# A change to a kernel

A Trainium2 kernel in raw Bass. Each change is traced through the code before it is run; then its result is given, and at the end why.

## The inputs

From the reference program:

~~~python
kernel_name = 'mk_hybrid_d1_jaxref_r8_bd9ab5'
~~~

The reference program's inputs, by name, type and shape:

~~~text
L0_attn_a_x: float32 [4, 1024, 256]
L0_attn_a_lora_start_indices: int32 [4]
L0_attn_a_Wq: float32 [256, 256]
L0_attn_a_Aq: float32 [4, 16, 256]
L0_attn_a_Bq: float32 [4, 256, 16]
L0_attn_a_Wk: float32 [256, 256]
L0_attn_a_Ak: float32 [4, 16, 256]
L0_attn_a_Bk: float32 [4, 256, 16]
L0_attn_a_Wv: float32 [256, 256]
L0_attn_a_Av: float32 [4, 16, 256]
L0_attn_a_Bv: float32 [4, 256, 16]
L0_attn_a_Wo: float32 [256, 256]
L0_attn_a_Ao: float32 [4, 16, 256]
L0_attn_a_Bo: float32 [4, 256, 16]
L0_attn_b_w_in: float32 [256, 1288]
L0_attn_b_conv_w: float32 [768, 4]
L0_attn_b_conv_b: float32 [768]
L0_attn_b_dt_bias: float32 [8]
L0_attn_b_A_log: float32 [8]
L0_attn_b_D: float32 [8]
L0_attn_b_norm_w: float32 [512]
L0_attn_b_w_out: float32 [512, 256]
L0_ffn_Wr: float32 [256, 4]
L0_ffn_br: float32 [4]
L0_ffn_Wg: float32 [4, 256, 1024]
L0_ffn_Wu: float32 [4, 256, 1024]
L0_ffn_Wd: float32 [4, 1024, 256]
~~~

## The kernel

This version passes the check below. Parts that the changes do not touch are left out, as marked.

~~~python
from contextlib import ExitStack
import numpy as np
import concourse.bass as bass
from concourse import mybir
F32 = mybir.dt.float32
F32R = mybir.dt.float32r
BF16 = mybir.dt.bfloat16
I32 = mybir.dt.int32
U32 = mybir.dt.uint32
ALU = mybir.AluOpType
ACT = mybir.ActivationFunctionType
AX = mybir.AxisListType.X
P = 128
BATCH, SEQ, D = 4, 1024, 256
DT = D // P
T = SEQ // P
NT = BATCH * T
HEADS, DH = 16, 16
# ... lines 19 to 21 left out
EXPERTS, FF = 4, 1024
SLOTS = NT + EXPERTS - 1
# ... lines 24 to 27 left out
IN_PROJ = 2 * INNER + 2 * STATE + MHEADS
# ... lines 29 to 43 left out
    def __init__(self, eng, sem, base=0):
        self.eng, self.sem, self.base, self.n = eng, sem, base, 0
    def __call__(self, ins, wait=True):
# ... lines 47 to 53 left out
    step(nc.vector.memset(var_eps, 0.0), wait=False)
# ... lines 55 to 59 left out
def attention(nc, X, C, A):
    HALF = T // 2
# ... lines 62 to 128 left out
    BANK = {e: i % BANKS for i, e in enumerate(entries)}
    BY_DVE = [e for e in entries if e[0] in ("lora", "out")]
    BY_ACT = [e for e in entries if e[0] in ("xt", "qk", "v", "max")]
    PIECES = [e for e in entries if e[0] != "chunk"]
# ... lines 133 to 140 left out
    with ExitStack() as held, ExitStack() as ctx:
        sems = Semaphores(nc, held)
        def sb(name, shape, dt=F32):
            return ctx.enter_context(nc.sbuf_tensor("a_" + name, shape, dt))
        def sem(name):
            return sems("a_" + name)
        ps_e = ctx.enter_context(nc.psum_tensor("a_ps_e", [P, 2, 2, 512], F32))
        ps_m = ctx.enter_context(nc.psum_tensor("a_ps_m", [P, BANKS, 512], F32))
# ... lines 149 to 167 left out
        mean_var = sb("mean_var", [P, NT, 2])
        var_eps = sb("var_eps", [P, NT])
        rstd = sb("rstd", [P, NT])
        xn = sb("xn", [P, HALF, D])
# ... lines 172 to 182 left out
        stats = C["stats"]
        scr = [nc.dram_tensor(f"a_scr_{n}", (2, HEADS // 2, 4, DH, SEQ), F32, kind="Internal").ap() for n in "qk"]
        sums_d = nc.dram_tensor("a_sums", (2, 2, 2, GROUP, 512), F32, kind="Internal").ap()
        w_in, x_in, tables_in = sem("w_in"), [sem(f"x_in{b}") for b in range(BATCH)], sem("tables_in")
        dve_step, pool_step, wt_ps, wt_sb, scr_ready, scr_filled = (
            sem(n) for n in ("dve_step", "pool_step", "wt_ps", "wt_sb", "scr_ready", "scr_filled"))
        var_ready, rstd_ready, picked_ready, selected, ones_ready = (
            sem(n) for n in ("var_ready", "rstd_ready", "picked_ready", "selected", "ones_ready"))
        xn_ready, piece_ps, piece_act, piece_dve = (
            sem(n) for n in ("xn_ready", "piece_ps", "piece_act", "piece_dve"))
# ... lines 193 to 204 left out
        def rows(r):
# ... lines 206 to 208 left out
        def _(sp):
# ... lines 210 to 234 left out
            def keep(blk, i):
                sp.wait_ge(low_ready, 4 * blk + i + 1)
                n, half = i % 2, i // 2
                to = scr[n][blk % 2, :, :, :, half * 512:(half + 1) * 512]
# ... lines 239 to 251 left out
            def divide(U, c):
                B = U // 2
# ... lines 254 to 288 left out
        def _(dve):
# ... lines 290 to 302 left out
            def moments(b):
                for t in range(b * T, (b + 1) * T):
                    step(nc.vector.bn_stats(stats[:, t], X[:, t]), wait=t + 1 == (b + 1) * T)
                for t in range(b * T, (b + 1) * T):
                    step(nc.vector.bn_aggr(mean_var[:, t], stats[:, t]), wait=t + 1 == (b + 1) * T)
                nc.vector.tensor_scalar(var_eps[:, b * T:(b + 1) * T], mean_var[:, b * T:(b + 1) * T, 1], LN_EPS, None,
                                        ALU.add).then_inc(var_ready, 1)
            def norm(b, t):
                if t == 0:
                    dve.wait_ge(rstd_ready, b + 1)
                if t == 0 and b >= 1:
                    dve.wait_ge(piece_ps, PIECE_NO["xt", b - 1, 3] + 1)
                if t == HALF:
                    dve.wait_ge(piece_ps, PIECE_NO["xt", b, 1] + 1)
                nc.vector.tensor_scalar(xn[:, t % HALF], X[:, b * T + t], mean_var[:, b * T + t, 0:1],
                                        rstd[:, b * T + t:b * T + t + 1], ALU.subtract, ALU.mult).then_inc(xn_ready, 1)
# ... lines 319 to 325 left out
            def add_out(b, i):
                e = "out", b, i
                dve.wait_ge(piece_ps, PIECE_NO[e] + 1)
                to = X[:, b * T + 2 * i:b * T + 2 * i + 2]
                nc.vector.tensor_tensor(to, to, ps_m[:, BANK[e]].rearrange("p (t d) -> p t d", t=2), ALU.add
                                        ).then_inc(piece_dve, 1)
            def maxima(k0, k1):
                for k in range(k0, k1):
                    p, (i, c, r) = k // NC, CHUNKS[k % NC]
                    bank, w = BANK["chunk", k], width(k)
# ... lines 336 to 394 left out
        def _(pool):
# ... lines 396 to 446 left out
            def scale(B, c):
# ... lines 448 to 510 left out
        def _(act):
            def evacuate(e):
                act.wait_ge(piece_ps, PIECE_NO[e] + 1)
                what, k, i = e[0], e[1], e[-1]
                bank = ps_m[:, BANK[e]]
                if what == "xt":
                    if k >= 1 and i == 0:
                        act.wait_ge(piece_ps, max(PIECE_NO["qk", 2 * k - 1, 3], PIECE_NO["v", k - 1, 3]) + 1)
                    nc.scalar.copy(x_t[:, i % 2, i // 2 * 512:i // 2 * 512 + 512], bank).then_inc(piece_act, 1)
                elif what == "qk":
                    if k >= 1:
                        act.wait_ge(low_ready, 4 * (k - 1) + i + 1)
                    nc.scalar.copy(raw[:, i], bank).then_inc(piece_act, 1)
                elif what == "v":
# ... lines 525 to 528 left out
                    to = vals[:, k % 2, 2 * i:2 * i + 2].rearrange("p t (h c) -> p t h c", c=17)[:, :, 0:HEADS, 0:DH]
                    nc.scalar.copy(to, bank.rearrange("p (t h d) -> p t h d", t=2, h=HEADS)).then_inc(piece_act, 1)
                else:
                    if k >= 2:
                        act.wait_ge(rows_in[(k - 2) % BUFS], 32 * ((k - 2) // BUFS + 1))
                    nc.scalar.copy(less_t[:, k % 2], bank[0:2 * T, 0:P]).then_inc(piece_act, 1)
            def round_high(blk, i):
# ... lines 536 to 540 left out
                nc.scalar.copy(high[:, i % 2].bitcast(F32R), raw[:, i]).then_inc(high_ready, 1)
            def take_sums(U, c):
# ... lines 543 to 546 left out
                nc.scalar.copy(acc[:, c], ps_a[:]).then_inc(acc_sb, 1)
# ... lines 548 to 555 left out
            for m in range(4):
                act.wait_ge(wt_ps, m + 1)
                nc.scalar.copy(w_t[:, m], ps_e[:, m // 2, m % 2, :].rearrange("p (t d) -> p t d", t=DT)).then_inc(wt_sb, 1)
            for m in range(4):
                act.wait_ge(wt_ps, 5 + m)
                nc.scalar.copy(b_t[:, m], ps_e[0:64, m // 2, m % 2, 0:D]).then_inc(wt_sb, 1)
# ... lines 562 to 593 left out
        def _(pe):
            ident = C["ident"]
            pe.wait_ge(w_in, 16 * 12)
# ... lines 597 to 618 left out
            def low_rank(b, m):
                bank = bank_of(("lora", b, m))
# ... lines 621 to 627 left out
            def turn_x(b, i):
                bank = bank_of(("xt", b, i))
                d, half = i % 2, i // 2
                pe.wait_ge(xn_ready, b * T + half * HALF + HALF)
# ... lines 632 to 634 left out
            def project(blk, i):
                bank = bank_of(("qk", blk, i))
# ... lines 637 to 643 left out
            def values(b, i):
                bank = bank_of(("v", b, i))
# ... lines 646 to 652 left out
            def project_out(b, i):
                bank = bank_of(("out", b, i))
# ... lines 655 to 662 left out
            def turn_less(p):
                bank = bank_of(("max", p))
                pe.wait_ge(less_ready, p + 1)
                nc.tensor.transpose(bank[0:2 * T, 0:P], less[:, p % 2], ident).then_inc(piece_ps, 1)
# ... lines 667 to 679 left out
            def scores(k):
                p, (i, c, r) = k // NC, CHUNKS[k % NC]
                bank = bank_of(("chunk", k))
                if k % NC == 0:
                    pe.wait_ge(pair_in[p % BUFS], 32 * (p // BUFS + 1))
                w = width(k)
                nc.tensor.matmul(bank[:, 0:w], q_st[rows(r), p % BUFS, i * P:(i + 1) * P],
                                 k_st[rows(r), p % BUFS, 512 * c:512 * c + w], start=True, stop=True).then_inc(score_ps, 1)
            def shifted(U, n):
# ... lines 689 to 737 left out
def routed_ffn(nc, X, C, F, name):
    FT = FF // P
    HALVES = 2
    PER = NT // HALVES
    XE = 4
    MARKS = 3
    with ExitStack() as held, ExitStack() as ctx:
        sems = Semaphores(nc, held)
        def sb(n, shape, dt=F32):
            return ctx.enter_context(nc.sbuf_tensor(name + n, shape, dt))
        def sem(n):
            return sems(name + n)
        ps_g = ctx.enter_context(nc.psum_tensor(name + "ps_g", [P, 2, 512], F32))
        ps_u = ctx.enter_context(nc.psum_tensor(name + "ps_u", [P, 2, 512], F32))
        ps_h = ctx.enter_context(nc.psum_tensor(name + "ps_h", [P, 2, 512], F32))
        ps_x = ctx.enter_context(nc.psum_tensor(name + "ps_x", [P, 512], F32))
        ps_y = ctx.enter_context(nc.psum_tensor(name + "ps_y", [P, 512], F32))
        w_gu = sb("w_gu", [P, EXPERTS, DT, 2, FF])
        w_hi = sb("w_hi", [P, EXPERTS, DT, 2 * FF], F32R)
        w_d = sb("w_d", [P, EXPERTS, FT, D])
        w_r = sb("w_r", [P, DT, 32])
        lanes = sb("lanes", [P, 1 + P])
        b_r = sb("b_r", [P, EXPERTS])
        mean_var = sb("mean_var", [P, NT, 2])
# ... lines 762 to 767 stand in the diff
        hot = sb("hot", [P, NT, EXPERTS])
        taken = sb("taken", [P, NT])
        hot_b = sb("hot_b", [P, NT, EXPERTS], BF16)
        before_b = sb("before_b", [P, P], BF16)
        ones_b = sb("ones_b", [P, P], BF16)
        ones = sb("ones", [P, NT])
        upto = sb("upto", [P, NT, EXPERTS])
        place = sb("place", [P, NT, EXPERTS])
# ... lines 776 to 780 left out
        part_w = sb("part_w", [P, 3, NT])
        part_b = sb("part_b", [P, 3, NT], BF16)
        owner = sb("owner", [P, 2, SLOTS])
        owner_i = sb("owner_i", [P, SLOTS], I32)
        marks = sb("marks", [P, 2, MARKS, SLOTS])
        token = sb("token", [P, SLOTS])
        token_i = sb("token_i", [P, SLOTS], U32)
        scale = sb("scale", [P, SLOTS])
        xe_stats = sb("xe_stats", [P, 2, 6])
        xe_mv = sb("xe_mv", [P, 2, 2])
        xe_ve = sb("xe_ve", [P, 2])
# ... lines 792 to 799 stand in the diff
            "p (t m s) -> p t m s", t=NT, m=2 * MARKS)
        gate, hid, hid_t = (flat[:, FF * k:FF * (k + 1)] for k in range(3))
        free = 2048 + NT * MARKS * SLOTS
        xe = flat[:, free:free + XE * D].rearrange("p (a d) -> p a d", a=XE)
        xe_n = flat[:, free + XE * D:free + (XE + 2) * D].rearrange("p (a d) -> p a d", a=2)
        rows = flat[:, free + (XE + 2) * D:free + (XE + 4) * D].rearrange("p (a d) -> p a d", a=2)
# ... lines 806 to 819 stand in the diff
            sem(n) for n in ("spread", "rs_ready", "xe_normed", "xe_ps", "xe_sb", "xe_split"))
        gate_ps, gate_sb, up_ps, hid_ready, ht_ps, ht_lo, ht_hi, y_ps, row_sb = (
            sem(n) for n in ("gate_ps", "gate_sb", "up_ps", "hid_ready", "ht_ps", "ht_lo", "ht_hi", "y_ps", "row_sb"))
        def fetches(k, n):
            return 16 * (F["turn"] * len(range(k, SLOTS, XE)) + len(range(k, n, XE)))
        def sends(k, n):
# ... lines 826 to 833 stand in the diff
        block = ctx.enter_context(nc.Block())
        @block.sync
        def _(sp):
            sp.wait_ge(cleared, 1)
# ... lines 838 to 849 stand in the diff
            if F["turn"] == 0:
                for k in range(2):
                    sp.wait_ge(sent[k], sends(k, SLOTS))
                back = y_rows.rearrange("(t p) d -> p t d", p=P)
                for b in range(BATCH):
                    sp.dma_start(X[:, b * T:(b + 1) * T], back[:, b * T:(b + 1) * T]).then_inc(returned[b], 16)
        @block.vector
# ... lines 857 to 862 stand in the diff
            def moments(b):
                for t in range(b * T, (b + 1) * T):
                    step(nc.vector.bn_stats(C["stats"][:, t], X[:, t]), wait=t + 1 == (b + 1) * T)
                for t in range(b * T, (b + 1) * T):
# ... lines 867 to 899 stand in the diff
            step(nc.vector.tensor_scalar(hot[:], logits[:], 0.0, None, ALU.is_equal))
            step(nc.vector.tensor_copy(taken[:], hot[:, :, 0]))
            for e in range(1, EXPERTS):
# ... lines 903 to 911 stand in the diff
                step(nc.vector.tensor_tensor_scan(upto[:, :, e], ones[:], totals[:, :, e], 0.0, ALU.mult, ALU.add),
                     wait=e + 1 == EXPERTS)
            step(nc.vector.tensor_tensor(place[:], upto[:], totals, ALU.subtract))
            step(nc.vector.tensor_tensor(place[:], place[:], ps_g[:, 0, 0:P].rearrange("p (t e) -> p t e", e=EXPERTS),
                                         ALU.add))
            step(nc.vector.tensor_tensor(over[:], upto[:, NT - 1, :].unsqueeze(2).to_broadcast([P, EXPERTS, NT]),
                                         C["tile_tokens"].unsqueeze(1).to_broadcast([P, EXPERTS, NT]), ALU.is_gt))
            step(nc.vector.tensor_reduce(tiles[:], over[:], AX, ALU.add))
# ... lines 920 to 932 left out
            dve.wait_ge(saved, 16 * BATCH)
            wide = [P, NT, SLOTS]
            step(nc.vector.tensor_tensor(at_slot[:, :, 0], slot[:].unsqueeze(2).to_broadcast(wide),
                                         C["slot_no"].unsqueeze(1).to_broadcast(wide), ALU.is_equal))
            step(nc.vector.tensor_tensor(at_slot[:, :, 1], at_slot[:, :, 0],
                                         C["tile_tokens"].unsqueeze(2).to_broadcast(wide), ALU.mult), wait=False)
            nc.vector.tensor_scalar(at_slot[:, :, 2], at_slot[:, :, 0], lanes[:, 0:1], None, ALU.mult).then_inc(slot_ready, 1)
            for q in range(4):
                some = slice(q * T, (q + 1) * T)
# ... lines 942 to 945 left out
            for e in range(2, EXPERTS):
                step(nc.vector.tensor_scalar(owner[:, 1, :], C["slot_no"], first[:, e:e + 1], None, ALU.is_ge))
                step(nc.vector.tensor_tensor(owner[:, 0, :], owner[:, 0, :], owner[:, 1, :], ALU.add))
            nc.vector.tensor_copy(owner_i[:], owner[:, 0, :]).then_inc(owner_ready, 1)
            dve.wait_ge(token_ps, 1)
            step(nc.vector.tensor_copy(marks[:, 0], ps_g[:, 0, 0:MARKS * SLOTS].rearrange("p (m s) -> p m s", m=MARKS)))
            step(nc.vector.tensor_scalar(token[:], marks[:, 0, 0], -float(NT * P), float(NT * P), ALU.mult, ALU.add))
# ... lines 953 to 969 stand in the diff
                step(nc.vector.bn_aggr(xe_mv[:, j % 2], xe_stats[:, j % 2]))
                nc.vector.tensor_scalar(xe_ve[:, j % 2:j % 2 + 1], xe_mv[:, j % 2, 1:2], LN_EPS, None, ALU.add
                                        ).then_inc(spread, 1)
            def center(j):
                dve.wait_ge(rs_ready, j + 1)
                if j >= 2:
                    dve.wait_ge(xe_ps, j - 1)
                nc.vector.tensor_scalar(xe_n[:, j % 2], xe[:, j % XE], xe_mv[:, j % 2, 0:1], xe_rs[:, j % 2:j % 2 + 1],
                                        ALU.subtract, ALU.mult).then_inc(xe_normed, 1)
            def take(j):
                dve.wait_ge(xe_ps, j + 1)
                nc.vector.tensor_copy(xe_hi[:], ps_x[:, 0:D]).then_inc(xe_sb, 1)
# ... lines 982 to 984 left out
            def combine(j):
                dve.wait_ge(up_ps, j + 1)
                dve.wait_ge(gate_sb, j + 1)
                nc.vector.tensor_tensor(hid, gate, ps_u[:].rearrange("p b f -> p (b f)"), ALU.mult
                                        ).then_inc(hid_ready, 1)
            def hidden(j):
                dve.wait_ge(ht_ps, j + 1)
                nc.vector.tensor_copy(hid_t[:, 0:512], ps_h[:, 0]).then_inc(ht_lo, 1)
            def result(j):
                dve.wait_ge(y_ps, j + 1)
                if j >= 2:
# ... lines 996 to 1014 stand in the diff
                if j >= 1:
                    result(j - 1)
                if j + 2 < SLOTS:
                    center(j + 2)
            result(SLOTS - 1)
            if F["turn"] == 0:
                for b in range(BATCH):
                    dve.wait_ge(returned[b], 16)
                    for t in range(b * T, (b + 1) * T):
                        last = nc.vector.bn_stats(C["stats"][:, t], X[:, t])
# ... lines 1025 to 1035 stand in the diff
                nc.gpsimd.indirect_dma_start(
                    out=xe[:, j % XE], out_offset=None, in_=x_rows,
                    in_offset=bass.IndirectOffsetOnAxis(ap=token_i[:, j:j + 1], axis=0),
                    bounds_check=NT * P - 1, oob_is_err=False).then_inc(fetched[j % XE], 16)
            def send(j):
                pool.wait_ge(row_sb, j + 1)
                nc.gpsimd.indirect_dma_start(
                    out=y_rows, out_offset=bass.IndirectOffsetOnAxis(ap=token_i[:, j:j + 1], axis=0),
                    in_=rows[:, j % 2], in_offset=None, bounds_check=NT * P - 1, oob_is_err=False
                    ).then_inc(sent[j % 2], 16)
            def root(j):
                pool.wait_ge(spread, j + 1)
                if j >= 2:
                    pool.wait_ge(xe_normed, j - 1)
                inverse_root(nc, xe_rs[:, j % 2:j % 2 + 1], xe_ve[:, j % 2:j % 2 + 1], C).then_inc(rs_ready, 1)
# ... lines 1051 to 1064 stand in the diff
                if j + 2 < SLOTS:
                    root(j + 2)
                if j >= 1:
                    send(j - 1)
                if j + 3 < SLOTS:
                    fetch(j + 3)
            send(SLOTS - 1)
            for k in range(2):
# ... lines 1073 to 1097 stand in the diff
                if j >= 1:
                    act.wait_ge(hid_ready, j)
                nc.scalar.activation(gate, ps_g[:].rearrange("p b f -> p (b f)"), ACT.Silu).then_inc(gate_sb, 1)
            def hidden(j):
                act.wait_ge(ht_ps, j + 1)
                nc.scalar.copy(hid_t[:, 512:1024], ps_h[:, 1]).then_inc(ht_hi, 1)
            for j in range(SLOTS):
                activate(j)
                hidden(j)
        @block.tensor
# ... lines 1108 to 1125 stand in the diff
                                                stop=(d == DT - 1), tile_position=(0, 32 * u))
# ... lines 1127 to 1143 stand in the diff
            pe.wait_ge(hot_ready, 1)
# ... lines 1145 to 1166 stand in the diff
                    pe.wait_ge(xe_split, j)
                for d in range(DT):
                    last = nc.tensor.transpose(ps_x[:, d * P:(d + 1) * P], xe_n[:, j % 2, d * P:(d + 1) * P], ident)
                last.then_inc(xe_ps, 1)
# ... lines 1171 to 1177 stand in the diff
                        high = w_hi[:, bass.ds(e, 1), :, col:col + 512]
                        low = w_gu[:, bass.ds(e, 1), :, k, c * 512:(c + 1) * 512].bitcast(F32R)
                        terms = [(xe_hi, high), (xe_hi, low), (xe_lo, high)]
                        for n, (x, w) in enumerate(terms):
                            if x is xe_lo and col == 0:
                                pe.wait_ge(xe_split, j + 1)
                            for d in range(DT):
                                last = nc.tensor.matmul(ps[:, c], x[:, d * P:(d + 1) * P],
                                                        w[:, :, d].rearrange("p a f -> p (a f)"),
                                                        start=(n == d == 0), stop=(n == len(terms) - 1 and d == DT - 1))
                    last.then_inc(done, 1)
            def down(j, e):
                pe.wait_ge(ht_lo, j + 1)
# ... lines 1191 to 1196 stand in the diff
                    last = nc.tensor.matmul(ps_y[:, 0:D], hid_t[:, f * P:(f + 1) * P],
                                            w_d[:, bass.ds(e, 1), f].rearrange("p a d -> p (a d)"), start=(f == 0),
                                            stop=(f == FT - 1))
                last.then_inc(y_ps, 1)
            def turn_hidden(j):
                pe.wait_ge(hid_ready, j + 1)
                for f in range(FT):
                    last = nc.tensor.transpose(ps_h[:, f // 4, (f % 4) * P:(f % 4 + 1) * P], hid[:, f * P:(f + 1) * P],
                                               ident)
                last.then_inc(ht_ps, 1)
            def expert_of(j):
                return pe.value_load(owner_i[0:1, j:j + 1], min_val=0, max_val=EXPERTS - 1)
# ... lines 1209 to 1214 stand in the diff
                    turn(j + 1)
                turn_hidden(j)
            down(SLOTS - 1, expert_of(SLOTS - 1))
        ctx.close()
        sems.clear(name)
def mamba(nc, X, C, M):
    ZT = INNER // P
    with ExitStack() as ctx:
        def sb(n, shape, dt=F32):
            return ctx.enter_context(nc.sbuf_tensor("m_" + n, shape, dt))
        def sem(n):
            return C["sems"]("m_" + n)
        def ps(n, banks=1):
            return ctx.enter_context(nc.psum_tensor("m_ps_" + n, [P, banks, 512], F32))
        ps_r, ps_t, ps_b, ps_y, ps_o, ps_s, ps_z = ps("r", 2), ps("t"), ps("b"), ps("y"), ps("o"), ps("s"), ps("z")
        w_in = sb("w_in", [P, DT, IN_PROJ])
# ... lines 1231 to 1240 left out
        mean_var = sb("mean_var", [P, NT, 2])
        var_eps = sb("var_eps", [P, NT])
        rstd = sb("rstd", [P, NT])
        xn = sb("xn", [P, 2, D])
        xn_t = sb("xn_t", [P, DT, SEQ])
# ... lines 1246 to 1270 left out
        loaded, fixed, step_done, act_fixed, stats_ready, rstd_ready, stats_step = (
            sem(n) for n in ("loaded", "fixed", "step_done", "act_fixed", "stats_ready", "rstd_ready", "stats_step"))
        xn_ready, xn_added, xt_ps, xt_sb, conv_ps, pre_ready, conv_ready, xbc_ready = (
            sem(n) for n in ("xn_ready", "xn_added", "xt_ps", "xt_sb", "conv_ps", "pre_ready", "conv_ready", "xbc_ready"))
        z_ps, z_ready, dt_ps, dt_step, dt_exp, dta_ready, sums_ps, sums_ready, exps_ready = (
            sem(n) for n in ("z_ps", "z_ready", "dt_ps", "dt_step", "dt_exp", "dta_ready", "sums_ps", "sums_ready",
                             "exps_ready"))
        turned_ps, gram_ps, decay_ps, b_ready, decay_ready, mix_ready, xdt_ready, xds_ready = (
            sem(n) for n in ("turned_ps", "gram_ps", "decay_ps", "b_ready", "decay_ready", "mix_ready", "xdt_ready",
                             "xds_ready"))
        diag_ps, off_ps, state_ps, state_ready, y_sum, gate_step, y_ready, sq_ready, mean_ready, rms_ready = (
            sem(n) for n in ("diag_ps", "off_ps", "state_ps", "state_ready", "y_sum", "gate_step", "y_ready",
                             "sq_ready", "mean_ready", "rms_ready"))
        yt_ps, yt_sb, out_ps, x_added, off_used = (sem(n) for n in ("yt_ps", "yt_sb", "out_ps", "x_added", "off_used"))
# ... lines 1285 to 1288 left out
        def _(sp):
            sp.dma_start(w_in[:], M["w_in"].rearrange("(t p) e -> p t e", p=P)).then_inc(loaded, 16)
            sp.dma_start(w_out[:], M["w_out"].rearrange("(t p) d -> p t d", p=P)).then_inc(loaded, 16)
            with nc.allow_non_contiguous_dma(reason="a few hundred words of parameters"):
                sp.dma_start(norm_w[:], M["norm_w"].rearrange("(t p) -> p t", p=P)).then_inc(loaded, 16)
                sp.dma_start(conv_b[:], M["conv_b"].rearrange("(t p) -> p t", p=P)).then_inc(loaded, 16)
                sp.dma_start(conv_w[:], M["conv_w"].rearrange("(t p) k -> p t k", p=P)).then_inc(loaded, 16)
            sp.dma_start(dt_bias[:], spread(M["dt_bias"])).then_inc(loaded, 16)
            sp.dma_start(a_neg[:, 0], spread(M["A_log"])).then_inc(loaded, 16)
            sp.dma_start(skip[:], spread(M["D"])).then_inc(loaded, 16)
            sp.wait_ge(loaded, 16 * 8)
# ... lines 1300 to 1308 left out
        def _(dve):
            row_stats(nc, Steps(dve, stats_step), [], C["stats"], mean_var, var_eps[:], stats_ready)
            dve.wait_ge(loaded, 16 * 8)
            step = Steps(dve, fixed)
            step(nc.vector.tensor_copy(ident_b[:], C["ident"]))
# ... lines 1314 to 1321 left out
            dve.wait_ge(rstd_ready, 1)
            NSTEP = CT * (TAPS - 2) + 7 + 2 + T
            with dve.Fori(0, BATCH) as b:
                step = Steps(dve, step_done, b * NSTEP)
                for t in range(T):
                    if t >= 2:
                        dve.wait_ge(xt_ps, b * T + t - 1)
                        dve.wait_ge(xn_added, b * T + t - 1)
                    nc.vector.tensor_scalar(xn[:, t % 2], x_tile(b, t), mean_var[:, bass.ds(b * T + t, 1), 0],
                                            rstd[:, bass.ds(b * T + t, 1)], ALU.subtract, ALU.mult
                                            ).then_inc(xn_ready, 1)
# ... lines 1333 to 1342 left out
                def flat(w):
# ... lines 1344 to 1347 left out
                nc.vector.scalar_tensor_tensor(flat(e), flat(v), -1.0, flat(v), ALU.mult, ALU.max).then_inc(dt_step, 1)
                dve.wait_ge(dt_exp, b * 2 + 1)
                nc.vector.tensor_scalar(u, e, 1.0, None, ALU.add).then_inc(dt_step, 1)
# ... lines 1351 to 1361 left out
                dve.wait_ge(sums_ps, b + 1)
# ... lines 1363 to 1365 left out
                nc.vector.tensor_tensor(acs[:, 1], two[:, 1], acs[:, 0], ALU.subtract).then_inc(sums_ready, 1)
# ... lines 1367 to 1369 left out
                def front(t):
                    N = b * T + t
                    dve.wait_ge(turned_ps, N + 1)
# ... lines 1373 to 1384 left out
                def middle(t):
# ... lines 1386 to 1394 left out
                    nc.vector.tensor_tensor(state[:], state[:], by_head(ps_s[:, 0]), ALU.add).then_inc(state_ready, 1)
                    dve.wait_ge(off_used, N + 1)
                    dve.wait_ge(diag_ps, N + 1)
                    nc.vector.tensor_tensor(y[:, t % 2], y[:, t % 2], by_head(ps_y[:, 0]), ALU.add).then_inc(y_sum, 1)
# ... lines 1399 to 1403 left out
                def last(t):
# ... lines 1405 to 1408 left out
                    nc.vector.scalar_tensor_tensor(x_tile(b, t), ps_z[:, 0, 0:D], rms[:], x_tile(b, t), ALU.mult,
                                                   ALU.add).then_inc(x_added, 1)
# ... lines 1411 to 1426 left out
        def _(pool):
            pool.wait_ge(stats_ready, 1)
            inverse_root(nc, rstd[:], var_eps[:], C).then_inc(rstd_ready, 1)
            with pool.Fori(0, BATCH) as b:
                for t in range(T):
                    pool.wait_ge(xn_ready, b * T + t + 1)
                    nc.gpsimd.tensor_tensor(x_tile(b, t), x_tile(b, t), xn[:, t % 2], ALU.add).then_inc(xn_added, 1)
                def weigh(t):
# ... lines 1435 to 1437 left out
                    nc.gpsimd.tensor_tensor(xds[:], xdt[:], heads(e_rest[:, t]), ALU.mult).then_inc(xds_ready, 1)
# ... lines 1439 to 1447 left out
                for t in range(T):
# ... lines 1449 to 1453 left out
                    nc.gpsimd.tensor_tensor(y[:, t % 2], y[:, t % 2], xskip[:, t % 2], ALU.add).then_inc(gate_step, 1)
                    pool.wait_ge(gate_step, N + 1)
                    nc.gpsimd.tensor_tensor(y[:, t % 2], y[:, t % 2], by_head(z_act[:, t]), ALU.mult).then_inc(y_ready, 1)
# ... lines 1457 to 1460 left out
        def _(act):
# ... lines 1462 to 1464 left out
            with act.Fori(0, BATCH) as b:
# ... lines 1466 to 1474 left out
                def channels(n):
                    c = ORDER[n]
                    for k, bank in enumerate((ps_y, ps_o)):
# ... lines 1478 to 1482 left out
                        nc.scalar.activation(conv[:, n % 2, 512 * k:512 * (k + 1)], bank[:, 0], ACT.Identity,
                                             scale=conv_w[:, c, 3:4], bias=conv_b[:, c:c + 1]).then_inc(pre_ready, 1)
# ... lines 1485 to 1530 left out
                def turned(t):
                    N = b * T + t
                    act.wait_ge(yt_ps, N + 1)
                    if t >= 1:
                        act.wait_ge(out_ps, N)
                    nc.scalar.copy(y_t[:], ps_y[:, 0]).then_inc(yt_sb, 1)
# ... lines 1537 to 1549 left out
        def _(pe):
            ident = C["ident"]
            pe.wait_ge(loaded, 16 * 8)
            pe.wait_ge(fixed, 4 + ZT + 1)
            with pe.Fori(0, BATCH) as b:
# ... lines 1555 to 1569 left out
                for n, c in enumerate(ORDER):
# ... lines 1571 to 1585 left out
                    if n == 0:
                        pe.wait_ge(dta_ready, b + 1)
                        flat = dta[:].rearrange("p t h -> p (t h)")
# ... lines 1589 to 1691 left out
def program(nc, I, out, phases):
    with ExitStack() as ctx:
        X = ctx.enter_context(nc.sbuf_tensor("x_res", [P, NT, D], F32))
        table = ctx.enter_context(nc.sbuf_tensor("table", [P, CONSTS], F32))
        C = {
# ... lines 1697 to 1705 left out
        C["stats"] = ctx.enter_context(nc.sbuf_tensor("row_statistics", [P, NT, 6], F32))
        C["sems"] = Semaphores(nc, ctx)
        C["begun"] = begun = ctx.enter_context(nc.semaphore("begun"))
# ... lines 1709 to 1720 left out
def phase_ffn(which):
    def phase(nc, X, C, I, out):
        F = {k: I["L0_ffn_" + k] for k in ("Wr", "br", "Wg", "Wu", "Wd")}
        F["lanes"] = I["const_lanes"]
        F["x_rows"] = nc.dram_tensor(which + "x_rows", (NT * P, D), F32, kind="Internal").ap()
        F["turn"] = ("g1_", "g2_").index(which)
        F["y_rows"] = (nc.dram_tensor(which + "y_rows", (NT * P, D), F32, kind="Internal").ap() if F["turn"] == 0
# ... lines 1728 to 1734 left out
def kernel(**inputs):
# ... lines 1736 to 1739 left out
    I = {k: nc.dram_tensor(k, a.shape, mybir.dt.from_np(a.dtype), kind="ExternalInput").ap()
# ... lines 1741 to 1744 left out
~~~

## The check

Each version is built for the chip and then run in the instruction-level simulator with its race detector on. The run must end, and the outputs must be finite and agree with the reference within bounds. A version can fail by a data race, a semaphore race, a deadlock, NaN or inf, wrong values, a read of memory that it has not written, or a refusal by the build. The simulator fills memory that was never written with NaN and refuses most reads of bytes that still belong to an earlier tile. The race detector takes semaphore waits and drains, with what follows from them, as order. Queue order serves between TensorE's matmuls and transposes, except in the row-tile case below; on another engine it does not order a compute instruction's write after an earlier compute instruction's read, whatever the distance. It also counts as data races, when nothing orders them, two engines on one PSUM bank and 32-partition quadrant, reads included; two matmuls from different row tiles of one tiling mode into one bank and quadrant; and two Pool instructions in which different Q7 cores both read or both write the same 16 partitions, the cores being counted from each operand's start partition. A wait on an engine's compute instruction covers its earlier compute instructions. Most reads of SBUF or PSUM bytes last written under another tensor's name are refused, padding included.

## Change 1, to the kernel above

~~~diff
--- before.py
+++ after.py
@@ -762,6 +762,8 @@
         var_eps = sb("var_eps", [P, NT])
         rstd = sb("rstd", [P, NT])
         logits = sb("logits", [P, NT, EXPERTS])
+        w_sums = sb("w_sums", [P, EXPERTS])
+        shift = sb("shift", [P, NT, EXPERTS])
         best = sb("best", [P, NT])
         expd = sb("expd", [P, NT, EXPERTS])
         top_w = sb("top_w", [P, NT])
@@ -792,8 +794,8 @@
         xe_rs = sb("xe_rs", [P, 2])
         later = w_d[:].rearrange("p e f d -> p (e f d)")
         xn_t = later[:, 0:4096].rearrange("p (a g q) -> p a g q", a=DT, g=4)
-        xn = later[:, 4096:5120].rearrange("p (a d) -> p a d", a=4)
-        logits_t = later[:, 5120:5632]
+        logits_t = later[:, 4096:4608]
+        ones_f = later[:, 4608:4608 + P]
         flat = X[:].rearrange("p t d -> p (t d)")
         at_row = flat[:, 0:2048].bitcast(BF16).rearrange("p (t c) -> p t c", c=P)
         at_slot = flat[:, 2048:2048 + NT * MARKS * SLOTS].bitcast(BF16).rearrange(
@@ -806,14 +808,16 @@
         xe_hi = sb("xe_hi", [P, D], F32R)
         xe_lo = sb("xe_lo", [P, D], F32R)
         warm = sb("warm", [P, 1])
-        loaded, saved, cleared, w_in, wd_in = (sem(n) for n in ("loaded", "saved", "cleared", "w_in", "wd_in"))
+        loaded, saved, cleared, wd_in = (sem(n) for n in ("loaded", "saved", "cleared", "wd_in"))
+        w_in = [sem(f"w_in{e}") for e in range(EXPERTS)]
+        sums_ps, sums_taken = sem("sums_ps"), sem("sums_taken")
         step_done, var_ready, rstd_ready = (sem(n) for n in ("step_done", "var_ready", "rstd_ready"))
-        xn_ready, xt_ps, xt_sb, logits_ps, logits_sb, turned_ps, shifted, exp_ready = (
-            sem(n) for n in ("xn_ready", "xt_ps", "xt_sb", "logits_ps", "logits_sb", "turned_ps", "shifted", "exp_ready"))
+        xt_ps, xt_sb, logits_ps, logits_sb, turned_ps, shifted, exp_ready = (
+            sem(n) for n in ("xt_ps", "xt_sb", "logits_ps", "logits_sb", "turned_ps", "shifted", "exp_ready"))
         hot_ready, rank_ps, owner_ready, row_ready, slot_ready, weight_ready, token_ps, scale_ps, token_ready = (
             sem(n) for n in ("hot_ready", "rank_ps", "owner_ready", "row_ready", "slot_ready", "weight_ready", "token_ps",
                              "scale_ps", "token_ready"))
-        hi_ready, lo_dve, lo_pool, used = (sem(n) for n in ("hi_ready", "lo_dve", "lo_pool", "used"))
+        hi_ready, lo_ready, scale_ready = (sem(n) for n in ("hi_ready", "lo_ready", "scale_ready"))
         fetched = [C["sems"](f"rows_fetched{k}") for k in range(XE)]
         sent = [C["sems"](f"rows_sent{k}") for k in range(2)]
         spread, rs_ready, xe_normed, xe_ps, xe_sb, xe_split = (
@@ -826,8 +830,6 @@
             return 16 * (F["turn"] * len(range(k, SLOTS, 2)) + len(range(k, n, 2)))
         returned = [sem(f"returned{b}") for b in range(BATCH)]
         PIECES = [(e, d) for e in range(EXPERTS) for d in range(DT)]
-        BY_DVE = [(0, 1), (1, 1), (2, 1), (3, 1)]
-        BY_POOL = [x for x in PIECES if x not in BY_DVE]
         def columns(e):
             return w_gu[:, e].rearrange("p t k f -> p t (k f)")
         x_rows, y_rows = F["x_rows"], F["y_rows"]
@@ -838,12 +840,12 @@
             sp.dma_start(w_r[:, :, 0:EXPERTS], F["Wr"].rearrange("(t p) e -> p t e", p=P)).then_inc(loaded, 16)
             sp.dma_start(b_r[:], F["br"].rearrange("(a e) -> a e", a=1).to_broadcast([P, EXPERTS])).then_inc(loaded, 16)
             sp.dma_start(lanes[:], F["lanes"]).then_inc(loaded, 16)
+            for e in range(EXPERTS):
+                for k, w in enumerate(("Wg", "Wu")):
+                    sp.dma_start(w_gu[:, e, :, k], F[w][e].rearrange("(t p) f -> p t f", p=P)).then_inc(w_in[e], 16)
             tiled = x_rows.rearrange("(t p) d -> p t d", p=P)
             for b in range(BATCH):
                 sp.dma_start(tiled[:, b * T:(b + 1) * T], X[:, b * T:(b + 1) * T]).then_inc(saved, 16)
-            for e in range(EXPERTS):
-                for k, w in enumerate(("Wg", "Wu")):
-                    sp.dma_start(w_gu[:, e, :, k], F[w][e].rearrange("(t p) f -> p t f", p=P)).then_inc(w_in, 16)
             sp.wait_ge(turned_ps, HALVES)
             for e in range(EXPERTS):
                 sp.dma_start(w_d[:, e], F["Wd"][e].rearrange("(t p) d -> p t d", p=P)).then_inc(wd_in, 16)
@@ -857,6 +859,7 @@
         def _(dve):
             step = Steps(dve, step_done)
             nc.vector.memset(w_r[:], 0.0).then_inc(cleared, 1)
+            nc.vector.memset(ones_f, 1.0).then_inc(cleared, 1)
             step(nc.vector.memset(ones_b[:], 1.0), wait=False)
             step(nc.vector.memset(ones[:], 1.0), wait=False)
             step(nc.vector.tensor_copy(before_b[:], C["before"]))
@@ -867,33 +870,40 @@
                     step(nc.vector.bn_aggr(mean_var[:, t], C["stats"][:, t]), wait=t + 1 == (b + 1) * T)
                 nc.vector.tensor_scalar(var_eps[:, b * T:(b + 1) * T], mean_var[:, b * T:(b + 1) * T, 1], LN_EPS, None,
                                         ALU.add).then_inc(var_ready, 1)
-            def norm(t):
-                if t >= 4:
-                    dve.wait_ge(xt_ps, t // 4)
-                nc.vector.tensor_scalar(xn[:, t % 4], X[:, t], mean_var[:, t, 0:1], rstd[:, t:t + 1], ALU.subtract,
-                                        ALU.mult).then_inc(xn_ready, 1)
             def lower(n):
-                e, d = BY_DVE[n]
-                dve.wait_ge(hi_ready, e + 1)
+                e, d = PIECES[n]
+                dve.wait_ge(hi_ready, n + 1)
                 nc.vector.tensor_tensor(columns(e)[:, d].bitcast(F32R), columns(e)[:, d], w_hi[:, e, d].bitcast(F32),
-                                        ALU.subtract).then_inc(lo_dve, 1)
-            moments(0)
-            moments(1)
+                                        ALU.subtract).then_inc(lo_ready, 1)
             for b in range(BATCH):
-                dve.wait_ge(rstd_ready, b + 1)
-                for t in range(b * T, (b + 1) * T):
-                    norm(t)
-                if b + 2 < BATCH:
-                    moments(b + 2)
+                moments(b)
             def all_experts(v):
                 return v.unsqueeze(2).to_broadcast([P, NT, EXPERTS])
+            dve.wait_ge(sums_ps, 1)
+            nc.vector.tensor_copy(w_sums[:], ps_y[:, 0:EXPERTS]).then_inc(sums_taken, 1)
+            dve.wait_ge(sums_taken, 1)
             dve.wait_ge(loaded, 48)
-            for h in range(HALVES):
+            dve.wait_ge(rstd_ready, BATCH)
+            per_tile = [P, NT, EXPERTS]
+            step(nc.vector.tensor_tensor(var_eps[:], mean_var[:, :, 0], rstd[:], ALU.mult))
+            step(nc.vector.tensor_tensor(shift[:], all_experts(var_eps[:]), w_sums[:].unsqueeze(1).to_broadcast(per_tile),
+                                         ALU.mult))
+            step(nc.vector.tensor_tensor(shift[:], b_r[:].unsqueeze(1).to_broadcast(per_tile), shift[:], ALU.subtract))
+            def scores(h):
+                some = slice(h * PER, (h + 1) * PER)
                 dve.wait_ge(turned_ps, h + 1)
                 step(nc.vector.tensor_tensor(
-                    logits[:, h * PER:(h + 1) * PER].rearrange("p (u k) e -> p u k e", k=4),
+                    logits[:, some].rearrange("p (u k) e -> p u k e", k=4),
                     (ps_x, ps_y)[h][:].rearrange("p (k u c) -> p u k c", k=4, u=4)[:, :, :, 0:EXPERTS],
-                    b_r[:].unsqueeze(1).unsqueeze(1).to_broadcast([P, 4, 4, EXPERTS]), ALU.add))
+                    rstd[:, some].rearrange("p (u k) -> p u k", k=4).unsqueeze(3).to_broadcast([P, 4, 4, EXPERTS]),
+                    ALU.mult))
+                step(nc.vector.tensor_tensor(logits[:, some], logits[:, some], shift[:, some], ALU.add))
+            for n in range(2):
+                lower(n)
+            scores(0)
+            for n in range(2, 4):
+                lower(n)
+            scores(1)
             step(nc.vector.tensor_reduce(best[:], logits[:], AX, ALU.max))
             nc.vector.tensor_tensor(logits[:], logits[:], all_experts(best[:]), ALU.subtract).then_inc(shifted, 1)
             dve.wait_ge(shifted, 1)
@@ -903,9 +913,6 @@
                 step(nc.vector.tensor_tensor(hot[:, :, e], hot[:, :, e], taken[:], ALU.is_gt))
                 step(nc.vector.tensor_tensor(taken[:], hot[:, :, e], taken[:], ALU.add))
             nc.vector.tensor_copy(hot_b[:], hot[:]).then_inc(hot_ready, 1)
-            dve.wait_ge(exp_ready, 1)
-            step(nc.vector.tensor_reduce(best[:], expd[:], AX, ALU.add))
-            step(nc.vector.reciprocal(top_w[:], best[:]))
             dve.wait_ge(rank_ps, 1)
             totals = ps_g[:, 1, 0:P].rearrange("p (t e) -> p t e", e=EXPERTS)
             for e in range(EXPERTS):
@@ -953,17 +960,25 @@
             step(nc.vector.tensor_tensor(token[:], token[:], marks[:, 0, 1], ALU.add))
             step(nc.vector.tensor_tensor(token[:], token[:], marks[:, 0, 2], ALU.add))
             nc.vector.tensor_copy(token_i[:], token[:]).then_inc(token_ready, 1)
-            step(nc.vector.tensor_copy(part_b[:, 0], top_w[:]))
-            step(nc.vector.tensor_tensor(part_w[:, 0], top_w[:], part_b[:, 0], ALU.subtract))
-            step(nc.vector.tensor_copy(part_b[:, 1], part_w[:, 0]))
-            step(nc.vector.tensor_tensor(part_w[:, 1], part_w[:, 0], part_b[:, 1], ALU.subtract))
-            step(nc.vector.tensor_copy(part_b[:, 2], part_w[:, 1]))
-            for m in range(3):
-                nc.vector.tensor_tensor(at_slot[:, :, MARKS + m], at_slot[:, :, 0],
-                                        part_b[:, m].unsqueeze(2).to_broadcast(wide), ALU.mult
-                                        ).then_inc(weight_ready, 1)
-            for n in range(len(BY_DVE)):
-                lower(n)
+            def weights():
+                dve.wait_ge(exp_ready, 1)
+                step(nc.vector.tensor_reduce(best[:], expd[:], AX, ALU.add))
+                step(nc.vector.reciprocal(top_w[:], best[:]))
+                step(nc.vector.tensor_copy(part_b[:, 0], top_w[:]))
+                step(nc.vector.tensor_tensor(part_w[:, 0], top_w[:], part_b[:, 0], ALU.subtract))
+                step(nc.vector.tensor_copy(part_b[:, 1], part_w[:, 0]))
+                step(nc.vector.tensor_tensor(part_w[:, 1], part_w[:, 0], part_b[:, 1], ALU.subtract))
+                step(nc.vector.tensor_copy(part_b[:, 2], part_w[:, 1]))
+                for m in range(3):
+                    nc.vector.tensor_tensor(at_slot[:, :, MARKS + m], at_slot[:, :, 0],
+                                            part_b[:, m].unsqueeze(2).to_broadcast(wide), ALU.mult
+                                            ).then_inc(weight_ready, 1)
+            def scales():
+                dve.wait_ge(scale_ps, 1)
+                step(nc.vector.tensor_copy(marks[:, 1], ps_y[:, 0:MARKS * SLOTS].rearrange("p (m s) -> p m s", m=MARKS)))
+                step(nc.vector.tensor_tensor(scale[:], marks[:, 1, 0], marks[:, 1, 1], ALU.add))
+                nc.vector.tensor_tensor(scale[:], scale[:], marks[:, 1, 2], ALU.add).then_inc(scale_ready, 1)
+                dve.wait_ge(scale_ready, 1)
             def stats(j):
                 dve.wait_ge(fetched[j % XE], fetches(j % XE, j + 1))
                 step(nc.vector.bn_stats(xe_stats[:, j % 2], xe[:, j % XE]))
@@ -996,19 +1011,20 @@
                     dve.wait_ge(sent[j % 2], sends(j % 2, j))
                 nc.vector.scalar_tensor_tensor(rows[:, j % 2], ps_y[:, 0:D], scale[:, j:j + 1], xe[:, j % XE], ALU.mult,
                                                ALU.add).then_inc(row_sb, 1)
-            for j in range(2):
-                stats(j)
-                center(j)
-            dve.wait_ge(scale_ps, 1)
-            step(nc.vector.tensor_copy(marks[:, 1], ps_g[:, 1, 0:MARKS * SLOTS].rearrange("p (m s) -> p m s", m=MARKS)))
-            step(nc.vector.tensor_tensor(scale[:], marks[:, 1, 0], marks[:, 1, 1], ALU.add))
-            nc.vector.tensor_tensor(scale[:], scale[:], marks[:, 1, 2], ALU.add).then_inc(used, 1)
-            dve.wait_ge(used, 1)
+            for n in range(4, len(PIECES)):
+                lower(n)
+            stats(0)
+            center(0)
+            stats(1)
             take(0)
+            center(1)
+            weights()
             for j in range(SLOTS):
                 if j + 2 < SLOTS:
                     stats(j + 2)
                 combine(j)
+                if j == 0:
+                    scales()
                 if j + 1 < SLOTS:
                     take(j + 1)
                 hidden(j)
@@ -1025,11 +1041,6 @@
                 step(last)
         @block.gpsimd
         def _(pool):
-            def lower(n):
-                e, d = BY_POOL[n]
-                pool.wait_ge(hi_ready, e + 1)
-                nc.gpsimd.tensor_tensor(columns(e)[:, d].bitcast(F32R), columns(e)[:, d], w_hi[:, e, d].bitcast(F32),
-                                        ALU.subtract).then_inc(lo_pool, 1)
             def fetch(j):
                 if j >= XE:
                     pool.wait_ge(row_sb, j - XE + 1)
@@ -1051,14 +1062,10 @@
             for b in range(BATCH):
                 pool.wait_ge(var_ready, b + 1)
                 inverse_root(nc, rstd[:, b * T:(b + 1) * T], var_eps[:, b * T:(b + 1) * T], C).then_inc(rstd_ready, 1)
-            for n in range(2):
-                lower(n)
             pool.wait_ge(saved, 16 * BATCH)
             pool.wait_ge(token_ready, 1)
             for j in range(3):
                 fetch(j)
-            for n in range(2, len(BY_POOL)):
-                lower(n)
             root(0)
             root(1)
             for j in range(SLOTS):
@@ -1073,25 +1080,36 @@
                 pool.wait_ge(sent[k], sends(k, SLOTS))
         @block.scalar
         def _(act):
-            def raise_high(e):
-                act.wait_ge(w_in, 16 * 2 * EXPERTS)
-                nc.scalar.copy(w_hi[:, e], columns(e)).then_inc(hi_ready, 1)
-            for g in range(2 * HALVES * 2):
+            def raise_high(n):
+                e, d = PIECES[n]
+                act.wait_ge(w_in[e], 32)
+                nc.scalar.copy(w_hi[:, e, d], columns(e)[:, d]).then_inc(hi_ready, 1)
+            def turned(g):
                 act.wait_ge(xt_ps, g + 1)
                 if g >= 4:
                     act.wait_ge(logits_ps, 1)
-                bank = (ps_g, ps_u)[g % 2]
-                nc.scalar.copy(xn_t[:, :, g % 4], bank[:]).then_inc(xt_sb, 1)
-                if g % 4 == 3:
-                    h = g // 4
-                    act.wait_ge(logits_ps, h + 1)
-                    if h >= 1:
-                        act.wait_ge(turned_ps, h)
-                    nc.scalar.copy(logits_t, ps_h[:, h]).then_inc(logits_sb, 1)
+                nc.scalar.copy(xn_t[:, :, g % 4], (ps_g, ps_u)[g % 2][:]).then_inc(xt_sb, 1)
+            def take_logits(h):
+                act.wait_ge(logits_ps, h + 1)
+                if h >= 1:
+                    act.wait_ge(turned_ps, h)
+                nc.scalar.copy(logits_t, ps_h[:, h]).then_inc(logits_sb, 1)
+            for g in range(4):
+                turned(g)
+            raise_high(0)
+            take_logits(0)
+            turned(4)
+            raise_high(1)
+            turned(5)
+            raise_high(2)
+            turned(6)
+            turned(7)
+            raise_high(3)
+            take_logits(1)
+            for n in range(4, len(PIECES)):
+                raise_high(n)
             act.wait_ge(shifted, 1)
             nc.scalar.activation(expd[:], logits[:], ACT.Exp).then_inc(exp_ready, 1)
-            for e in range(EXPERTS):
-                raise_high(e)
             nc.scalar.activation(warm[:], ones[:, 0:1], ACT.Silu)
             def activate(j):
                 act.wait_ge(gate_ps, j + 1)
@@ -1108,18 +1126,21 @@
         def _(pe):
             ident = C["ident"]
             def turn_group(g):
-                pe.wait_ge(xn_ready, 4 * g + 4)
                 if g >= 2:
                     pe.wait_ge(xt_sb, g - 1)
                 bank = (ps_g, ps_u)[g % 2]
                 for t in range(4):
                     for d in range(DT):
-                        last = nc.tensor.transpose(bank[:, d, t * P:(t + 1) * P], xn[:, t, d * P:(d + 1) * P], ident)
+                        last = nc.tensor.transpose(bank[:, d, t * P:(t + 1) * P], X[:, 4 * g + t, d * P:(d + 1) * P], ident)
                 last.then_inc(xt_ps, 1)
+            def sum_weights():
+                pe.wait_ge(cleared, 2)
+                pe.wait_ge(loaded, 48)
+                for d in range(DT):
+                    last = nc.tensor.matmul(ps_y[:, 0:32], ones_f, w_r[:, d], start=(d == 0), stop=(d == DT - 1))
+                last.then_inc(sums_ps, 1)
             def route(h):
                 pe.wait_ge(xt_sb, 4 * h + 4)
-                if h == 0:
-                    pe.wait_ge(loaded, 48)
                 for d in range(DT):
                     for u in range(4):
                         last = nc.tensor.matmul(ps_h[32 * u:32 * u + 32, h, :], w_r[:, d], xn_t[:, d, u], start=(d == 0),
@@ -1127,17 +1148,21 @@
                 last.then_inc(logits_ps, 1)
             def turn_logits(h):
                 pe.wait_ge(logits_sb, h + 1)
+                if h == 1:
+                    pe.wait_ge(sums_taken, 1)
                 for k in range(4):
                     last = nc.tensor.transpose((ps_x, ps_y)[h][:, k * P:(k + 1) * P], logits_t[:, k * P:(k + 1) * P],
                                                ident)
                 last.then_inc(turned_ps, 1)
-            for g in range(4):
+            for g in range(2):
+                turn_group(g)
+            sum_weights()
+            for g in range(2, 4):
                 turn_group(g)
             route(0)
-            for g in range(4, 6):
-                turn_group(g)
+            turn_group(4)
             turn_logits(0)
-            for g in range(6, 8):
+            for g in range(5, 8):
                 turn_group(g)
             route(1)
             turn_logits(1)
@@ -1145,22 +1170,17 @@
             oh = hot_b[:].rearrange("p t e -> p (t e)")
             nc.tensor.matmul(ps_g[:, 0, 0:P], before_b[:], oh, start=True, stop=True)
             nc.tensor.matmul(ps_g[:, 1, 0:P], ones_b[:], oh, start=True, stop=True).then_inc(rank_ps, 1)
-            def find(which, done):
+            def find(which, to, done):
                 for t in range(NT):
                     if which == 0 and t % T == 0:
                         pe.wait_ge(row_ready, t // T + 1)
-                    last = nc.tensor.matmul(ps_g[:, which, 0:MARKS * SLOTS], at_row[:, t],
+                    last = nc.tensor.matmul(to[:, 0:MARKS * SLOTS], at_row[:, t],
                                             at_slot[:, t, MARKS * which:MARKS * (which + 1)].rearrange("p m s -> p (m s)"),
                                             start=(t == 0), stop=(t == NT - 1))
                 last.then_inc(done, 1)
             pe.wait_ge(slot_ready, 1)
-            find(0, token_ps)
-            pe.wait_ge(weight_ready, 3)
-            find(1, scale_ps)
+            find(0, ps_g[:, 0], token_ps)
             pe.wait_ge(owner_ready, 1)
-            pe.wait_ge(hi_ready, EXPERTS)
-            pe.wait_ge(lo_dve, len(BY_DVE))
-            pe.wait_ge(lo_pool, len(BY_POOL))
             def turn(j):
                 pe.wait_ge(xe_normed, j + 1)
                 if j >= 1:
@@ -1171,7 +1191,8 @@
             def up(j, e):
                 pe.wait_ge(xe_sb, j + 1)
                 if j == 0:
-                    pe.wait_ge(used, 1)
+                    pe.wait_ge(hi_ready, len(PIECES))
+                    pe.wait_ge(lo_ready, len(PIECES))
                 for k, ps, done in ((0, ps_g, gate_ps), (1, ps_u, up_ps)):
                     for c in range(FF // 512):
                         col = k * FF + c * 512
@@ -1191,6 +1212,7 @@
                 pe.wait_ge(ht_hi, j + 1)
                 if j == 0:
                     pe.wait_ge(wd_in, 16 * EXPERTS)
+                    pe.wait_ge(scale_ready, 1)
                 if j >= 1:
                     pe.wait_ge(row_sb, j)
                 for f in range(FT):
@@ -1209,6 +1231,9 @@
             turn(0)
             for j in range(SLOTS):
                 up(j, expert_of(j))
+                if j == 0:
+                    pe.wait_ge(weight_ready, 3)
+                    find(1, ps_y, scale_ps)
                 if j >= 1:
                     down(j - 1, expert_of(j - 1))
                 if j + 1 < SLOTS:
~~~

### Trace

1. The diff, hunk by hunk:
 - New SBUF tensors `w_sums` (16 B per partition) and `shift` (512 B).
 - `xn` is dropped. `logits_t` becomes `later[:, 4096:4608]` and `ones_f` is `later[:, 4608:4736]`, both in `w_d`.
 - Semaphores: `w_in` becomes four; `sums_ps`, `sums_taken`, `lo_ready`, `scale_ready` come; `xn_ready`, `lo_dve`, `lo_pool`, `used` go.
 - SP: the weight loads move ahead of the save of X.
 - DVE: memset of `ones_f`; no `norm`; the shift arithmetic; all eight `lower`; `weights()` and `scales()` placed late.
 - Pool: its `lower` goes.
 - ACT: `raise_high` per piece, between the router copies.
 - PE: transposes read X; `sum_weights` into `ps_y`; `find(1)` goes to `ps_y`, after `up(0)`.

2. Router arithmetic. The new form is rstd·(x·W) − (mean·rstd)·ΣW + b. `sum_weights` multiplies `ones_f` [128,128] by `w_r[:, d]` [128,32], with d=0 starting and d=1 stopping. Each output row is ΣW over 256 inputs, and DVE takes columns 0:4. `shift = b_r - shift`, then `logits = ps * rstd + shift`. This equals (x−mean)·rstd·W + b. Axis check: `rstd[:, some]` as `(u k)` matches `logits` as `(u k) e`, each broadcast over e. The algebra holds; only rounding differs.

3. Is `ones_f` written before it is read? DVE memsets `w_r` and then `ones_f`, each adding 1 to `cleared`. PE does `pe.wait_ge(cleared, 2)` and `pe.wait_ge(loaded, 48)`. SP still waits for 1, which the first memset on the same in-order engine meets. The range 4608:4736 is clear of `xn_t` (0:4096) and `logits_t`. The `w_d` loads wait for `turned_ps` 2, which lies behind every PE read of that region. It closes.

4. `ps_y` in the router. PE writes it in `sum_weights`; DVE copies it after `sums_ps` 1 and raises `sums_taken`. `turn_logits(1)` waits for `sums_taken` before rewriting the bank. `ps_x` is another bank. `scores(1)` reads `ps_y` after `turned_ps` 2. No two engines meet in that bank.

5. Router queues by hand. PE: groups 0, 1, sums, 2, 3 (waits `xt_sb` 1 and 2), `route(0)` at `xt_sb` 4, group 4 at `xt_sb` 3, `turn_logits(0)` at `logits_sb` 1, group 5 at 4, group 6 at 5, group 7 at 6, `route(1)` at 8. ACT: turned 0 to 3, high 0, `take_logits(0)`, turned 4, high 1, turned 5, high 2, turned 6 and 7, high 3, `take_logits(1)` (`logits_ps` 2, `turned_ps` 1). DVE needs `hi_ready` 1 and 2 before `scores(0)`, 3 and 4 before `scores(1)`; none of those ACT pieces waits on DVE scores. ACT's Exp waits for `shifted` after issuing all eight pieces. There is no cycle.

6. High and low parts. `raise_high(n)` waits for `w_in[e]` 32, both loads of that expert. `lower(n)` overwrites `columns(e)[:, d]` after `hi_ready` n+1, the matching piece in ACT order. `up(0)` waits for 8 and 8. The Pool version's overlap is gone. It closes.

7. X as PE operand. The last group reads `X[:, 28:32]`. DVE's later writes of the `at_slot` views of X come after `scores(1)` waited for `turned_ps` 2, which follows all transposes on PE. That closes the write-after-read there. How an earlier phase hands X to PE lies in left-out lines.

8. Start of the expert loop. DVE: `lower` 4 to 7, `stats(0)`, `center(0)` (needs `rs_ready` 1), `stats(1)`, `take(0)`, `center(1)` (needs `rs_ready` 2), `weights()`, then `stats(2)`, `combine(0)`, `scales()`. Pool: fetch 0 to 2, then root 0 and 1. PE: `find(0)`, `turn(0)`, `up(0)`, wait `weight_ready` 3, `find(1)`. `weights()` depends only on `exp_ready`. `combine(0)` needs `up_ps` 1, and `scales()` needs `scale_ps` 1, which needs no `combine`. `down(0)` waits for `scale_ready`. It does not deadlock, and `ps_y` is handed over correctly.

9. What does `find(1)` read, now that it follows `up(0)`? Its stationary operand is `at_row[:, t]` for t = 0 to 31, and `at_row = flat[:, 0:2048].bitcast(BF16)`, i.e. X words 0 to 2047 with 64 words per t. Its moving operand is `at_slot`, words 2048 to 5407 (32·3·35 = 3360). The scratch views are `gate, hid, hid_t = (flat[:, FF * k:FF * (k + 1)] for k in range(3))` with FF = 1024: gate is words 0:1024, hid 1024:2048, hid_t 2048:3072. So `gate` is `at_row` for t = 0 to 15, and `hid` is t = 16 to 31.

10. Who writes `gate` first? ACT's `activate(0)` does `act.wait_ge(gate_ps, j + 1)`, that is 1; the `hid_ready` wait applies only for j ≥ 1. It then runs `nc.scalar.activation(gate, ps_g..., ACT.Silu).then_inc(gate_sb, 1)`. `gate_ps` reaches 1 inside `up(0)`, after the k = 0 half, before the `ps_u` matmuls and before `find(1)` is issued. Does another ACT wait hold it? Before `activate(0)` ACT has only Exp and the warm Silu. Nothing there refers to `scale_ps`.

11. So ACT writes words 0:1024 with no order against PE's 16 matmuls that read them. In practice Silu starts during the second half of `up(0)`, so the one-hot rows can be overwritten before they are read. Formerly `find(1)` stood before every `up`, and `gate_ps` itself ordered the reads before the write.

12. Does DVE add a second one? `combine(0)` waits for `up_ps` 1 and `gate_sb` 1, then writes `hid`, words 1024:2048. `scales()`, holding the `scale_ps` wait, comes after `combine(0)` in program order. `up_ps` 1 also precedes `find(1)`. So the t = 16 to 31 reads are unordered as well.

13. `hid_t` over `at_slot`: both writers wait for `ht_ps` 1, raised by `turn_hidden(0)`, which follows `find(1)` on PE. That overlap is ordered. `xe` starts at word 5408, past `at_slot`, so the fetches do not touch it.

14. Weighing. The certain fault is the pair in steps 10 and 12: `gate` and `hid` written over `at_row` while `find(1)` still needs it, unordered on any schedule. Wrong scales, or NaN from fp32 halves read as bf16, would follow from it, but the conflicting access itself comes first under a race detector. The forecast is a data race in SBUF between ACT's Silu write (or DVE's product) and the PE read of `at_row` in `find(1)`.

Verdict before the run: it fails with a data race (chance of passing: 3 in 100).

### Result

The version failed with a data race.

~~~text
RaceCondition: Single-core race (core 0)
READ(x_res) without proper synchronization with prior op WRITE(x_res) which is Activation instruction #573, but this READ is only synchronized with Activation instructions through #571.
Prior Instruction I-11475 : ACT Activation wait:S[g1_gate_ps]>=1 out=[dt.float32@x_res_set:[[8192, 128], [1, 1024]]] in=[dt.float32@g1_ps_g_set:[[1024, 128], [1, 1024]], 0, 1, 0] func=ActivationFunctionType.Silu  update:S[g1_gate_sb]++1
Current Instruction I-11899 :  PE Matmult wait:S[g1_weight_ready]>=3 out=[dt.float32@g1_ps_y_set:[[512, 128], [1, 105]]] in=[dt.bfloat16@x_res_set+4201:[[16384, 128], [1, 105]], dt.bfloat16@x_res_set:[[16384, 128], [1, 128]]] start_tensor_calc=True stop_tensor_calc=False tile_size=(128, 128) tile_position=(0, 0) 
~~~

## Trying a fix

Step 10, weighed in step 11, found it: I-11475 is `activate(0)` writing 1024 words from `x_res` word 0; I-11899 is `find(1)` at t = 0. ACT is covered only through #571, not #573. Step 12's `hid` write is the same slip, curable through `gate_sb`.

~~~diff
--- before.py
+++ after.py
@@ -1114,4 +1114,6 @@
             def activate(j):
                 act.wait_ge(gate_ps, j + 1)
+                if j == 0:
+                    act.wait_ge(scale_ps, 1)
                 if j >= 1:
                     act.wait_ge(hid_ready, j)
~~~

`scale_ps` 1 comes from the last matmul of `find(1)`, so Silu now follows every read of `at_row`; `combine(0)` inherits that through `gate_sb` 1. No cycle arises: `find(1)` needs `weight_ready` 3, and `weights()` precedes `combine(0)`. The late position of `find(1)` stays. What remains is a hidden fault in left-out lines, or a routing choice changed by the new rounding of logits; both look less likely than a pass. Chance of passing: 88 in 100.

The patched version passed the check.

The run confirms that the order ACT lacked was the fault the check met; the patched version was not run on a chip. The patch cures it: `find(1)` ends before Silu or the product writes over `at_row`. It gives up the overlap of `activate(0)` with `find(1)` and the second half of `up(0)`. Issuing `find(1)` ahead of `up(0)` would also order the reads, but takes back that part of the change.

## Why change 1 failed

Where two engines share bytes and at least one of them writes, the later access must wait, directly or through other waits, for a semaphore that is raised after the earlier one. The Trainium skill's overview says engines run in parallel with only semaphores between them. Before the change `find(1, scale_ps)` stood ahead of every `up`, so `gate_ps` and `up_ps` ordered its reads too. A chip has no such order either: wherever Silu writes before the matmuls read, its results replace what `at_row` holds and the scales come out wrong. No chip run shows this.

The trace in hindsight. Steps 9 to 11 decided it. Step 10 says "Before `activate(0)` ACT has only Exp and the warm Silu"; eight `turned` copies, two `take_logits` and eight `raise_high` copies also precede it. None of them waits on `scale_ps`, so the conclusion stands. These counts hold: 3360 words, `at_slot` up to word 5407, 16 matmuls reading under `gate`. The second fault, `hid` over t = 16 to 31 in step 12, is real in the code, but no run shows it alone; in the patched version `gate_sb` 1 carries the order to `combine(0)`. The wrong scales or NaN of step 14 were not observed. Step 7 leaves the handover of X to left-out lines; the pass settles that for the simulator only.

To carry over. When a matmul is moved behind the instruction whose semaphore releases another engine, list every view that shares its operands' bytes and check that the wait of each writer that must come later still covers the moved read.
